# A change to a kernel

A Trainium2 kernel in raw Bass. Each change is traced through the code before it is run; then its result is given, and at the end why.

## The inputs

The reference program's inputs, by name, type and shape:

~~~text
L0_attn_x: float32 [8, 2048, 256]
L0_attn_Wqkv: float32 [256, 768]
L0_attn_bqkv: float32 [768]
L0_attn_Wg: float32 [256, 682]
L0_attn_bg: float32 [682]
L0_attn_Wu: float32 [256, 682]
L0_attn_bu: float32 [682]
L0_attn_Wd: float32 [682, 256]
L0_attn_bd: float32 [256]
L0_attn_g1: float32 [256]
L0_attn_b1: float32 [256]
L0_attn_g2: float32 [256]
L0_attn_b2: float32 [256]
L0_ffn_weight: float32 [256, 256]
~~~

## The kernel

This version passes the check below. Parts that the changes do not touch are left out, as marked.

~~~python
from contextlib import ExitStack
import concourse.bass as bass
from concourse import mybir
P = 128
D = 256
DC = D // P
H = 682
HF = H // P
# ... lines 9 to 14 stand in the diff
PAIRS = TILES // 2
GROUPS = BATCH * SEQ // TOK
GPB = SEQ // TOK
LEAD = GPB + 1
KVW = D + 2
LN_EPS = 1e-5
# ... lines 21 to 23 left out
HRING = 3
# ... lines 25 to 32 left out
def steps(text):
    return [(name, int(n)) for name, n in (step.split() for step in text.split(","))]
LATE_D = 4
TENSOR_JOBS = steps("""
    Q 0, K 0, D 4, Q 1, KV 0, K 1, KV 1, D 5, K 2, K 3, G 0, U 0, G 1, U 1, G 2, B 0, N 0, N 1, U 2,
    N 2, B 1, N 3, G 3, D 0, D 1, U 3, G 4, XK 0, TX 0, U 4, XK 1, TX 1, XK 2, XK 3, GU 5, D 2,
# ... lines 39 to 46 left out
VECTOR_STEPS = steps("""
    a_stats 0, zT_low 0, zT_low 1, q_elu 0, kv_bias 0, k_add 0, k_add 1, q_elu 1, kv_bias 1,
    kv_low 0, k_add 2, k_max 0, ffn_rows 0, k_max 1, kv_low 1, ffn_rows 1, q_low 0, ffn_rows 2,
    ffn_rows 3, q_low 1, k_add 3, last_stats 0, h_rows 0, h_rows 1, h_low 0, last_shift 0, h_low 1,
    attn 0, attn 1, k_low 0, k_max 2, h_rows 2, attn 2, h_low 2, a_norm 0, attn 3, k_low 1,
    q_aggregate 0, k_max 3, k_low 2, k_low 3, h_rows 3, attn_norm 0, h_low 3, xT_low 0, h_rows 4,
    xT_low 1, h_low 4, h_rows 5, h_low 5""")
GPSIMD_STEPS = steps("""
# ... lines 55 to 61 stand in the diff
    zT_high 0, zT_high 1, silu_gate 0, h_high 0, silu_gate 1, last_rows 0, h_high 1, last_rows 1,
    silu_gate 2, last_rows 2, h_high 2, last_rows 3, silu_gate 3, h_high 3, silu_gate 4, h_high 4,
    silu_gate 5, h_high 5""")
END_VECTOR = steps("""
    zT_low 0, zT_low 1, ffn_rows 0, ffn_rows 1, ffn_rows 2, ffn_rows 3, last_stats 0, h_rows 0,
    last_shift 0, h_low 0, h_rows 1, h_low 1, h_rows 2, h_low 2, h_rows 3, h_low 3, h_rows 4, h_low 4,
    h_rows 5, h_low 5""")
# ... lines 69 to 75 stand in the diff
    K 0, K 1, setup_bias_0 1, setup_bias_1 1, K 2, setup_bias_2 2, K 3, warm 0, warm 1, XK 0,
    setup_transposes 3, TX 0, TX 1, XK 1, XK 2, setup_sum 1, XK 3""")
FILL_SCALAR = steps("""
    setup_row_0 1, setup_abs 0, k_exp 0, k_exp 1, k_high 0, setup_d_high 2, setup_row_2 2, k_exp 2,
# ... lines 80 to 86 stand in the diff
    xn_low 0, a_rstd 0, xn_low 1, sum_k 0, sum_k 1, sum_k 2, setup_d_low 2, sum_k 3""")
def order_of(i, fill, steady, end, drain=()):
    return fill if i + 1 < 0 else steady if i < GROUPS - 1 else end if i < GROUPS else drain or end
def schedule(i):
    a, q, f = i + LEAD, i + 1, i
    jobs = []
    def add(kind, g, n):
        if 0 <= g < GROUPS or kind == "warm":
            jobs.append((kind, g, n))
    if a == 0:
        for n in range(FIRST_WARM):
            add("warm", -1, n)
        add("TX", 0, 0)
        add("TX", 0, 1)
    for kind, n in order_of(i, FILL_JOBS, TENSOR_JOBS, END_JOBS):
        if kind.startswith("setup_"):
            if n == a:
                add(kind, a, 0)
        elif kind != "KV" or q % GPB == 0:
# ... lines 106 to 112 stand in the diff
JOBS = [j for i in ITERATIONS for j in schedule(i) if j[0] not in OWN_BANK + SETUP_JOBS]
WARMS = [j for j in JOBS if j[0] == "warm"]
NUMBER = {j: n for n, j in enumerate(JOBS)}
def build_kernel(nc, x, wqkv, bqkv, wg, bg, wu, bu, wd, bd, g1, b1, g2, b2, wt, out):
    f32, f32r = mybir.dt.float32, mybir.dt.float32r
    ALU, ACT = mybir.AluOpType, mybir.ActivationFunctionType
    x_v = x.rearrange("b s d -> (b s) d").rearrange("(g t p) d -> g p t d", t=TILES, p=P)
    out_v = out.rearrange("b s d -> (b s) d").rearrange("(g t p) d -> g p t d", t=TILES, p=P)
    def row(v):
        return v.rearrange("(a n) -> a n", a=1)
    ctx = ExitStack()
    with ctx:
        def sb(name, shape, dt=f32):
            return ctx.enter_context(nc.sbuf_tensor(name, shape, dt))
        def sem(name):
            return ctx.enter_context(nc.semaphore(name))
        ident = sb("ident", [P, P])
# ... lines 130 to 135 stand in the diff
        NGU = (2 * HF + 1) * P
# ... lines 137 to 143 stand in the diff
        bq = sb("bq", [P, DC])
        bq1 = sb("bq1", [P, DC])
        nbq = sb("nbq", [P, DC])
        g1c = sb("g1c", [P, DC])
        b1c = sb("b1c", [P, DC])
        hb = sb("hb", [P, 2 * HC])
        hb0 = sb("hb0", [P, 2 * HC])
        hb1 = sb("hb1", [P, 2 * HC])
# ... lines 152 to 184 left out
        hs = sb("hs", [P, 2, TOK])
        h_h = sb("h_h", [P, HRING, TOK], f32r)
        h_l = sb("h_l", [P, HRING, TOK], f32r)
        ht = sb("ht", [P, TOK], f32r)
        rstd2 = sb("rstd2", [P, TILES])
        nmr2 = sb("nmr2", [P, TILES])
        bank = [ctx.enter_context(nc.psum_tensor(f"bank{n}", [P, 512], f32)) for n in range(RING)]
        xk_bank = ctx.enter_context(nc.psum_tensor("xk_bank", [P, 512], f32))
# ... lines 193 to 198 stand in the diff
        s_xa = [sem(f"s_xa{n}") for n in range(2)]
        s_xq = [sem(f"s_xq{n}") for n in range(3)]
        s_out = [sem(f"s_out{n}") for n in range(RZ)]
# ... lines 202 to 211 stand in the diff
        def job_bank(kind, g, n):
            return bank[NUMBER[kind, g, n] % RING]
        def hidden(g, c):
            return job_bank("U", g, c) if c < HF else hs[:, (HC * g + c) % 2, :]
        def freed(kind, g, n):
            return {
# ... lines 218 to 220 left out
                "B": ("sg", PAIRS * g + n + 1), "G": ("S", HC * g + n + 1),
                "warm": ("warm", WARMS.index((kind, g, n)) + 1 if kind == "warm" else 0),
                "U": ("hl", HC * g + n + 1), "GU": ("h", HC * g + n + 1),
            }[kind]
        bias_line = xq[:, 1:3, :, :].rearrange("p a t d -> p (a t d)")[0:1, 0:NGU]
        b1w = nc.dram_tensor("b1w", (NGU,), f32, kind="Internal").ap()
        ROW_PARTS = [slice(at, min(at + 512, NGU)) for at in range(0, NGU, 512)]
        block = ctx.enter_context(nc.Block())
        xk = hs[:, 0, :].rearrange("p (c n) -> p c n", c=DC)
        raw_qk = qp
        raw_t = hs
        rz_row = rz[:, :, :, :].rearrange("p a t d -> p (a t d)")
        raw_all = rz_row[:, 0:DC * NGU].rearrange("p (c n) -> p c n", c=DC)
        raw_gu, raw_tail = raw_all[:, :, 0:2 * HF * P], raw_all[:, :, 2 * HF * P:NGU]
        raw_d = sg[:, :, :, :].rearrange("p a t d -> p (a t) d")
# ... lines 236 to 244 left out
        def _(eng):
# ... lines 246 to 253 left out
            def rows(v):
                return v.rearrange("(c p) n -> p c n", p=P)
            load_xa(0)
            eng.dma_start(raw_qk[:, :, :], rows(wqkv[:, 0:2 * D])).then_inc(s_w["qk"], 16)
            eng.dma_start(raw_t[:, :, 0:D], rows(wt)).then_inc(s_w["t"], 16)
            eng.dma_start(bk1b[:, :], row(bqkv[D:2 * D]).to_broadcast([P, D])).then_inc(s_w["bk"], 16)
            load_xa(1)
            eng.wait_ge(s_clear, 3)
            for dst, v in ((bvb[:, :], bqkv[2 * D:3 * D]), (g1b[:, :], g1), (g2b[:, :], g2), (b2b[:, :], b2)):
                eng.dma_start(dst, row(v).to_broadcast([P, D])).then_inc(s_vec, 16)
            with nc.allow_non_contiguous_dma(reason="a few vectors as columns"):
                for dst, v in ((bq[:, :], bqkv[0:D]), (g1c[:, :], g1), (b1c[:, :], b1)):
                    eng.dma_start(dst, v.rearrange("(c p) -> p c", p=P)).then_inc(s_vec, 16)
                for at, v in ((0, bg), (HC, bu)):
# ... lines 268 to 282 stand in the diff
                a, q, last = i + LEAD, i + 1, i - 1
                if i == -1:
                    eng.wait_ge(S["w_row"], len(ROW_PARTS))
                    eng.dma_start(row(b1w), bias_line).then_inc(s_b1w, 16)
                    eng.wait_ge(s_b1w, 16)
                    load_xq(1)
                    load_xq(2)
                    with nc.allow_non_contiguous_dma(reason="a few vectors as columns"):
                        for n, tail in ((0, 0), (1, UT)):
                            eng.dma_start(hb1[:, n * HC:n * HC + HF],
# ... lines 293 to 300 stand in the diff
                    eng.wait_ge(S["o"], TILES * (last + 1))
                    eng.dma_start(out_v[last], rz[:, last % RZ, :, :]).then_inc(s_out[last % RZ], 16)
                if 3 <= q + 1 < GROUPS:
                    load_xq(q + 1)
            eng.wait_ge(S["o_last"], FIRST_OUT)
            eng.dma_start(out_v[last][:, 0:FIRST_OUT, :], rz[:, last % RZ, 0:FIRST_OUT, :])\
               .then_inc(s_out[last % RZ], 16)
            eng.wait_ge(S["o_last"], TILES)
            eng.dma_start(out_v[last][:, FIRST_OUT:TILES, :], rz[:, last % RZ, FIRST_OUT:TILES, :])\
               .then_inc(s_out_rest, 16)
            for n in range(RZ):
                eng.wait_ge(s_out[n], 16 * len(range(n, GROUPS, RZ)))
            eng.wait_ge(s_out_rest, 16)
        @block.gpsimd
# ... lines 315 to 321 stand in the diff
            eng.memset(one_zero[:, 0:1], 1.0).then_inc(s_cst, 1)
            eng.memset(one_zero[:, 1:2], 0.0).then_inc(s_cst, 1)
            eng.memset(ht[:, :].bitcast(f32), 1.0).then_inc(s_cst, 1)
# ... lines 325 to 330 stand in the diff
                    eng.wait_ge(S["xr"], TILES * (g - LN0 + 1))
                if k == 1:
                    eng.wait_ge(S["z"], TILES * g)
                if k == 2 and g:
                    eng.wait_ge(S["nm2"], g)
                    eng.wait_ge(S["n2"], TILES * g)
                eng.tensor_tensor(dst, ve[:, k, :], neg_half[:, 0:1].to_broadcast([P, TILES]),
                                  ALU.pow).then_inc(S[f"rs{k}"], 1)
            def xn_low(g, p):
# ... lines 340 to 342 left out
                t = slice(2 * p, 2 * p + 2)
                eng.tensor_tensor(xn_l[:, t, :], xn[:, t, :], xn_h[:, t, :].bitcast(f32),
                                  ALU.subtract).then_inc(S["xl"], 1)
            def sum_k(g, t):
                n, slot = TILES * g + t, (g // GPB) % 2
                eng.wait_ge(S["kp"], n + 1)
                if g % GPB == 0 and t == 0:
                    if g >= 2 * GPB:
                        eng.wait_ge(S["KV"], DC * (g // GPB - 1))
                    eng.tensor_copy(ksum[:, slot, :], kp[:, n % KP, :]).then_inc(S["ks"], 1)
                else:
                    eng.wait_ge(S["ks"], n)
                    eng.tensor_tensor(ksum[:, slot, :], ksum[:, slot, :], kp[:, n % KP, :],
                                      ALU.add).then_inc(S["ks"], 1)
            def each_tile(v):
                return v[:, :].unsqueeze(1).to_broadcast([P, TILES, D])
            def last_gain(g, t):
                if g < GROUPS - 1:
                    row_ = rz[:, g % RZ, t, :]
                    eng.wait_ge(S["n2"], TILES * g + t + 1)
                    eng.tensor_tensor(row_, row_, g2b[:, :], ALU.mult).then_inc(S["a"], 1)
            def last_offset(g, t):
                if g < GROUPS - 1:
                    row_ = rz[:, g % RZ, t, :]
                    eng.wait_ge(S["a"], TILES * g + t + 1)
                    eng.tensor_tensor(row_, row_, b2b[:, :], ALU.add).then_inc(S["b"], 1)
            def last_gate(g, t):
                if g < GROUPS - 1:
# ... lines 371 to 373 left out
                    eng.tensor_tensor(row_, row_, sg[:, g % SG, t, :], ALU.mult).then_inc(S["c"], 1)
            def last_add(g, t):
                if g < GROUPS - 1:
                    row_ = rz[:, g % RZ, t, :]
                    eng.wait_ge(S["c"], TILES * g + t + 1)
                    eng.tensor_tensor(row_, row_, xq[:, g % 3, t, :], ALU.add).then_inc(S["o"], 1)
            def end_terms(g, _):
# ... lines 381 to 383 left out
                eng.tensor_tensor(spare, sg[:, g % SG, :, :], each_tile(b2b), ALU.mult).then_inc(S["bs"], 1)
                eng.wait_ge(S["bs"], 1)
                eng.tensor_tensor(sg[:, g % SG, :, :], sg[:, g % SG, :, :], each_tile(g2b), ALU.mult)\
                   .then_inc(S["gs"], 1)
                eng.tensor_tensor(xq[:, g % 3, :, :], xq[:, g % 3, :, :], spare, ALU.add).then_inc(S["xb"], 1)
            def z_g1(g, t):
                row_ = rz[:, g % RZ, t, :]
                eng.wait_ge(S["TZ"], PAIRS * g + t // 2 + 1)
# ... lines 392 to 397 stand in the diff
                                  ALU.subtract).then_inc(S["w_dl"], 1)
            rstd(0, 0, rstd0[:, 0, :])
# ... lines 400 to 406 stand in the diff
                    "q_rstd": (q, lambda g, _: rstd(1, g, rstd1[:, :])),
                    "last_rstd": (last, lambda g, _: rstd(2, g, rstd2[:, :])), "setup_d_low": (a, setup_d_low)})
        @block.scalar
        def _(eng):
            def act(out_, in_, func, name, **kw):
                return eng.activation(out_, in_, func, **kw).then_inc(S[name], 1)
            def xn_high(g, p):
                t = slice(2 * p, 2 * p + 2)
# ... lines 415 to 418 left out
            def xT_high(g, p):
# ... lines 420 to 422 left out
                act(xT_h[:, g % XT, :, p * D:(p + 1) * D],
                    job_bank("TX", g, p)[:, :].rearrange("p (c n) -> p c n", c=DC), ACT.Copy, "xTh")
# ... lines 425 to 438 left out
            def q_exp(g, c):
# ... lines 440 to 444 left out
                act(qp[:, c, :], job_bank("Q", g, c)[:, :], ACT.Relu, "mQ", scale=-1.0, bias=nbq[:, c:c + 1])
# ... lines 446 to 463 left out
            def last_rows(g, t):
                if g < GROUPS - 1:
                    eng.wait_ge(S["nm2"], g + 1)
                    act(rz[:, g % RZ, t, :], rz[:, g % RZ, t, :], ACT.Identity, "n2",
                        scale=rstd2[:, t:t + 1], bias=nmr2[:, t:t + 1])
            def zT_high(g, p):
                eng.wait_ge(S["TZ"], PAIRS * g + p + 1)
                if g:
                    eng.wait_ge(S["GU"], g)
# ... lines 473 to 479 stand in the diff
                else:
                    eng.wait_ge(S["GU"], g + 1)
                    src = job_bank("GU", g, c)
                if n >= 2:
# ... lines 484 to 494 stand in the diff
                    if m >= HRING:
                        gb, cb = divmod(m - HRING, HF)
                        eng.wait_ge(S["D"], HC * gb + cb + 1)
                    dst = h_h[:, m % HRING, :]
# ... lines 499 to 505 stand in the diff
                    eng.wait_ge(S["XK"], TILES * (g + GPB))
                    if g == 0:
                        eng.wait_ge(S["w_ternT"], 1)
                    if g:
                        eng.wait_ge(S["KV"], DC * (g // GPB))
                        eng.wait_ge(S["h"], HC * (g - 1))
                    act(xk, xk_bank[:, :].rearrange("p (c n) -> p c n", c=DC), ACT.Copy, "xk")
            def kv_high(g, c):
                if g % GPB == 0:
                    eng.wait_ge(S["kv"], DC * (g // GPB) + c + 1)
                    if g:
                        eng.wait_ge(S["N"], TILES * g)
                    act(kv_h[:, c, :], job_bank("KV", g, c)[:, 0:KVW], ACT.Copy, "kvh")
            def silu_tern(g, p):
                eng.wait_ge(S["B"], PAIRS * g + p + 1)
# ... lines 521 to 534 stand in the diff
                act(wqk_h[:, :, 0:D], raw_qk[:, :, 0:D], ACT.Copy, "w_qkh")
            def setup_abs():
                eng.wait_ge(s_w["t"], 16)
                act(raw_t[:, :, D:2 * D], raw_t[:, :, 0:D], ACT.Abs, "w_abs", accum_out=tscale[:, 2:3])
            def row_copy(n):
                eng.wait_ge(S["w_b1w"], n + 1)
# ... lines 541 to 547 stand in the diff
            xn_high(0, 0)
            xn_high(0, 1)
            xT_high(0, 0)
            xT_high(0, 1)
            for i in ITERATIONS:
                a, q, f, last = i + LEAD, i + 1, i, i - 1
                run_steps(order_of(i, FILL_SCALAR, SCALAR_STEPS, END_SCALAR), {
# ... lines 555 to 562 left out
                    "xn_high": (a + 1, xn_high), "last_rows": (last, last_rows)})
        @block.vector
        def _(eng):
            def stats(k, g, t, rows):
# ... lines 567 to 569 left out
                eng.bn_stats(st[:, k, t, :], rows).then_inc(S[f"bn{k}"], 1)
            def aggregate(k, g):
# ... lines 572 to 579 left out
                eng.tensor_scalar(ve[:, k, :], mv[:, k, :, 1], LN_EPS, None, ALU.add)\
                   .then_inc(S[f"ve{k}"], 1)
            def a_stats(g, _=0):
# ... lines 583 to 586 left out
            def a_norm(g, _=0):
# ... lines 588 to 591 left out
                for t in range(TILES):
                    eng.tensor_scalar(xn[:, t, :], xa[:, g % 2, t, :], mv[:, 0, t, 0:1],
                                      rstd0[:, g % LN0, t:t + 1], ALU.subtract, ALU.mult).then_inc(S["xn"], 1)
                if g >= LN0:
                    eng.wait_ge(S["xr"], TILES * (g - LN0 + 1))
                eng.scalar_tensor_tensor(out=nmr0[:, g % LN0, :], in0=mv[:, 0, :, 0], scalar=-1.0,
                                         in1=rstd0[:, g % LN0, :], op0=ALU.mult, op1=ALU.mult).then_inc(S["nm0"], 1)
            def xT_low(g, p):
                eng.wait_ge(S["xTh"], PAIRS * g + p + 1)
                cols = slice(p * D, (p + 1) * D)
                eng.tensor_tensor(xT_l[:, g % XT, :, cols],
                                  job_bank("TX", g, p)[:, :].rearrange("p (c n) -> p c n", c=DC),
                                  xT_h[:, g % XT, :, cols].bitcast(f32), ALU.subtract).then_inc(S["xTl"], 1)
            def k_add(g, t):
# ... lines 606 to 609 left out
                eng.tensor_tensor(kp[:, n % KP, :], job_bank("K", g, t)[:, 0:D], bk1b[:, :],
                                  ALU.add).then_inc(S["k1"], 1)
            def k_max(g, t):
# ... lines 613 to 616 left out
            def k_low(g, t):
                n = TILES * g + t
                eng.wait_ge(S["kph"], n + 1)
                eng.tensor_tensor(kp_l[:, t, :], kp[:, n % KP, :], kp_h[:, t, :].bitcast(f32),
                                  ALU.subtract).then_inc(S["kpl"], 1)
            def q_elu(g, c):
                n = DC * g + c
                eng.wait_ge(S["eQ"], n + 1)
                eng.scalar_tensor_tensor(out=qp[:, c, :], in0=job_bank("Q", g, c)[:, :],
                                         scalar=bq1[:, c:c + 1], in1=qp[:, c, :],
                                         op0=ALU.add, op1=ALU.max).then_inc(S["qp"], 1)
            def q_low(g, c):
                eng.wait_ge(S["qph"], DC * g + c + 1)
                eng.tensor_tensor(qp_l[:, c, :], qp[:, c, :], qp_h[:, c, :].bitcast(f32),
                                  ALU.subtract).then_inc(S["qpl"], 1)
            def attn(g, t):
                n, num = TILES * g + t, job_bank("N", g, t)
                eng.wait_ge(S["N"], n + 1)
                eng.tensor_scalar(den[:, n % 2, 0:1], num[:, D:D + 1], ATTN_EPS, None, ALU.add)\
# ... lines 636 to 640 left out
                eng.scalar_tensor_tensor(out=rz[:, g % RZ, t, :], in0=num[:, 0:D],
                                         scalar=den[:, n % 2, 1:2], in1=rz[:, g % RZ, t, :],
                                         op0=ALU.mult, op1=ALU.add).then_inc(S["r"], 1)
                eng.wait_ge(S["r"], n + 1)
                stats(1, g, t, rz[:, g % RZ, t, :])
            def attn_norm(g, _=0):
# ... lines 647 to 649 left out
                eng.scalar_tensor_tensor(out=nmr1[:, :], in0=mv[:, 1, :, 0], scalar=-1.0,
                                         in1=rstd1[:, :], op0=ALU.mult, op1=ALU.mult).then_inc(S["nm1"], 1)
            def zT_low(g, p):
                eng.wait_ge(S["zTh"], PAIRS * g + p + 1)
                cols = slice(p * D, (p + 1) * D)
                eng.tensor_tensor(zT_l[:, :, cols],
# ... lines 656 to 679 stand in the diff
                row_ = rz[:, g % RZ, t, :]
                eng.tensor_tensor(row_, d_bank[t // 2][:, (t % 2) * D:(t % 2 + 1) * D], row_,
                                  ALU.add).then_inc(S["r2"], 1)
            def last_stats(g, _=0):
                for t in range(TILES):
                    eng.wait_ge(S["r2"], TILES * g + t + 1)
                    stats(2, g, t, rz[:, g % RZ, t, :])
                aggregate(2, g)
            def last_shift(g, _=0):
                if g < GROUPS - 1:
                    eng.wait_ge(S["rs2"], g + 1)
                    if g:
                        eng.wait_ge(S["n2"], TILES * g)
                    eng.scalar_tensor_tensor(out=nmr2[:, :], in0=mv[:, 2, :, 0], scalar=-1.0,
                                             in1=rstd2[:, :], op0=ALU.mult, op1=ALU.mult).then_inc(S["nm2"], 1)
            def end_rows(g, _=0):
                eng.wait_ge(S["ag2"], TILES * (g + 1))
                eng.wait_ge(S["gs"], 1)
                for t in range(TILES):
                    row_ = rz[:, g % RZ, t, :]
                    eng.scalar_tensor_tensor(out=row_, in0=row_, scalar=mv[:, 2, t, 0:1], in1=sg[:, g % SG, t, :],
                                             op0=ALU.subtract, op1=ALU.mult).then_inc(S["a_last"], 1)
                eng.wait_ge(S["rs2"], g + 1)
                eng.wait_ge(S["xb"], 1)
                for t in range(TILES):
                    row_ = rz[:, g % RZ, t, :]
                    eng.wait_ge(S["a_last"], t + 1)
                    eng.scalar_tensor_tensor(out=row_, in0=row_, scalar=rstd2[:, t:t + 1], in1=xq[:, g % 3, t, :],
                                             op0=ALU.mult, op1=ALU.add).then_inc(S["o_last"], 1)
            def kv_bias(g, c):
                if g % GPB == 0:
                    eng.wait_ge(S["KV"], DC * (g // GPB) + c + 1)
                    kv = job_bank("KV", g, c)
                    eng.scalar_tensor_tensor(out=kv[:, 0:D], in0=bvb[:, :], scalar=kv[:, D:D + 1],
                                             in1=kv[:, 0:D], op0=ALU.mult, op1=ALU.add).then_inc(S["kv"], 1)
            def kv_low(g, c):
                if g % GPB == 0:
                    eng.wait_ge(S["kvh"], DC * (g // GPB) + c + 1)
                    eng.tensor_tensor(kv_l[:, c, :], job_bank("KV", g, c)[:, 0:KVW],
                                      kv_h[:, c, :].bitcast(f32), ALU.subtract).then_inc(S["kvl"], 1)
            def setup_bk():
                eng.wait_ge(s_w["bk"], 16)
                eng.tensor_scalar(bk1b[:, :], bk1b[:, :], 1.0, None, ALU.add).then_inc(S["w_bk"], 1)
            def setup_qk_low(half):
                w = slice(half * D, (half + 1) * D)
                eng.wait_ge(S["w_qkh"], 2 - half)
                eng.tensor_tensor(wqk_l[:, :, w], raw_qk[:, :, w], wqk_h[:, :, w].bitcast(f32),
                                  ALU.subtract).then_inc(S["w_qkl"], 1)
            def setup_bq():
                eng.wait_ge(s_vec, 16 * VECTORS)
                eng.tensor_scalar(bq1[:, :], bq[:, :], 1.0, None, ALU.add).then_inc(S["w_bq1"], 1)
                eng.tensor_scalar(nbq[:, :], bq[:, :], -1.0, None, ALU.mult).then_inc(S["w_bq1"], 1)
            def setup_ternary():
                eng.wait_ge(S["w_sum"], 1)
                eng.tensor_scalar(tscale[:, 1:2], d_bank[1][:, 0:1], 1.0 / (D * D), SCALE_EPS,
                                  ALU.mult, ALU.max).then_inc(S["w_scale"], 1)
                eng.wait_ge(S["w_scale"], 1)
                eng.tensor_scalar(tscale[:, 0:1], tscale[:, 1:2], 0.5, None, ALU.mult)\
                   .then_inc(S["w_half"], 1)
                eng.wait_ge(S["w_half"], 1)
                eng.tensor_scalar(raw_t[:, :, D:2 * D], raw_t[:, :, 0:D], -1.0, tscale[:, 0:1],
                                  ALU.mult, ALU.is_gt).then_inc(S["w_neg"], 1)
                eng.wait_ge(S["w_neg"], 1)
                eng.scalar_tensor_tensor(out=raw_t[:, :, 0:D], in0=raw_t[:, :, 0:D], scalar=tscale[:, 0:1],
                                         in1=raw_t[:, :, D:2 * D], op0=ALU.is_gt, op1=ALU.subtract)\
                   .then_inc(S["w_tern"], 1)
            def setup_ternary_parts():
                eng.wait_ge(S["w_ternT"], 1)
                eng.tensor_copy(tern[:, :, :], d_bank[1][:, :].rearrange("p (c n) -> p c n", c=DC))\
                   .then_inc(S["w_tern_r"], 1)
            def setup_hidden_biases():
                eng.wait_ge(s_vec, 16 * VECTORS)
# ... lines 752 to 769 stand in the diff
            setup_bk()
            a_norm(0)
            setup_qk_low(1)
            xT_low(0, 0)
            xT_low(0, 1)
# ... lines 775 to 781 stand in the diff
                    "q_low": (q, q_low), "k_max": (a, k_max), "k_low": (a, k_low), "kv_bias": (q, kv_bias),
                    "kv_low": (q, kv_low), "ffn_rows": (last, ffn_rows),
                    "h_rows": (f, h_rows), "attn": (q, attn), "h_low": (f, h_low), "a_norm": (a + 1, a_norm),
                    "q_aggregate": (q, lambda g, _: aggregate(1, g)), "last_stats": (last, last_stats),
                    "attn_norm": (q, attn_norm), "last_shift": (last, last_shift),
                    "end_rows": (last, end_rows), "xT_low": (a + 1, xT_low)})
# ... lines 788 to 791 left out
        def _(eng):
            def products(dst, pairs, name, first=True, last=True, **kw):
                for n, (left, right) in enumerate(pairs):
                    ins = eng.matmul(dst, left, right, start=first and n == 0,
                                     stop=last and n == len(pairs) - 1, **kw)
                if name:
                    ins.then_inc(S[name], 1)
            def x_parts(g, t):
                s = slice(t * P, (t + 1) * P)
                return [(xT_h[:, g % XT, c, s], xT_l[:, g % XT, c, s]) for c in range(DC)]
            def transposes(dst, src, p, name):
                for c in range(DC):
                    for t in range(2):
                        ins = eng.transpose(dst[:, c * D + t * P:c * D + (t + 1) * P],
                                            src[:, 2 * p + t, c * P:(c + 1) * P], ident[:, :])
                ins.then_inc(S[name], 1)
            def TX(g, p, dst):
                eng.wait_ge(S["xn"], TILES * g + 2 * p + 2)
                transposes(dst, xn, p, "TX")
            def TZ(g, p, dst):
                eng.wait_ge(S["z"], TILES * g + 2 * p + 2)
                transposes(dst, rz[:, g % RZ, :, :], p, "TZ")
            def K(g, t, dst):
# ... lines 815 to 817 left out
                w = slice(D, 2 * D)
                products(dst[:, 0:D], [
                    pair for c, (xh, xl) in enumerate(x_parts(g, t))
                    for pair in parts3(xh, xl, wqk_h[:, c, w], wqk_l[:, c, w])], "K")
            def B(g, p, dst):
                if g == 0 and p == 0:
                    eng.wait_ge(S["w_tern_r"], 1)
                for t in range(2):
                    products(dst[:, t * D:(t + 1) * D],
                             [(part, tern[:, c, :]) for c, parts in enumerate(x_parts(g, 2 * p + t))
                              for part in parts], "B" if t else None)
            def Q(g, c, dst):
# ... lines 830 to 832 left out
                w = slice(c * P, (c + 1) * P)
                products(dst[:, :], [
# ... lines 835 to 837 left out
            def XK(g, t):
# ... lines 839 to 843 left out
                for c in range(DC):
                    w = slice(c * P, (c + 1) * P)
                    products(xk_bank[:, c * D:(c + 1) * D],
                             parts3(xn_h[:, t, w], xn_l[:, t, w], kp_h[:, t, :], kp_l[:, t, :]),
                             "XK" if c == DC - 1 else None, first=n == 0 and c == 0,
                             last=n == of - 1, skip_group_check=True)
            def KV(g, c, dst):
# ... lines 851 to 853 left out
                if g == 0:
                    eng.wait_ge(s_w["v"], 16)
                w = slice(c * P, (c + 1) * P)
                products(dst[:, 0:D], [(xk[:, k, w], wv[:, k, :]) for k in range(DC)], None)
                products(dst[:, D:KVW], [(ksum[:, batch % 2, w], one_zero[:, :])], "KV")
            def N(g, t, dst):
                eng.wait_ge(S["qpl"], DC * (g + 1))
                eng.wait_ge(S["kvl"], DC * (g // GPB + 1))
                s = slice(t * P, (t + 1) * P)
                products(dst[:, 0:KVW], [
                    pair for c in range(DC)
                    for pair in parts3(qp_h[:, c, s], qp_l[:, c, s], kv_h[:, c, :], kv_l[:, c, :])], "N")
            def gate_or_up(g, at, dst, name):
                eng.wait_ge(S["zTl"], PAIRS * (g + 1))
                if g == 0 and at == 0:
                    eng.wait_ge(S["w_gul"], 2)
                w = slice(at, at + P)
                products(dst[:, :], [
                    pair for k in range(DC)
                    for pair in parts3(wgu_h[:, k, w], wgu_l[:, k, w], zT_h[:, k, :], zT_l[:, k, :])], name)
            def G(g, c, dst):
                gate_or_up(g, c * P, dst, "G")
            def U(g, c, dst):
                gate_or_up(g, (HF + c) * P, dst, "G")
            def GU(g, c, dst):
                gate_or_up(g, 2 * HF * P, dst, "GU")
            def Dn(g, c):
                eng.wait_ge(S["hl"], HC * g + c + 1)
                if c == 0:
# ... lines 883 to 901 stand in the diff
                w = ROW_PARTS[n]
                products(d_bank[n % 2][0:1, 0:w.stop - w.start],
                         [(b1c[:, k:k + 1], raw_all[:, k, w]) for k in range(DC)], "w_b1w")
            def warm(g, n, dst):
                products(dst[:, :], [(ht[:, 0:P], ht[:, :])] * WARM_PRODUCTS, "warm")
            def setup_sum():
                eng.wait_ge(S["w_abs"], 1)
                eng.wait_ge(S["w_row"], 2)
                eng.matmul(d_bank[1][:, 0:1], ones[:, :], tscale[:, 2:3], start=True, stop=True)\
                   .then_inc(S["w_sum"], 1)
            def setup_transposes():
                eng.wait_ge(S["w_tern"], 1)
# ... lines 914 to 917 left out
                ins.then_inc(S["w_ternT"], 1)
            run = {"TX": TX, "TZ": TZ, "K": K, "B": B, "Q": Q, "KV": KV, "N": N, "G": G, "U": U, "GU": GU,
# ... lines 920 to 956 left out
~~~

## The check

Each version is built for the chip and then run in the instruction-level simulator with its race detector on. The run must end, and the outputs must be finite and agree with the reference within bounds. A version can fail by a data race, a semaphore race, a deadlock, NaN or inf, wrong values, a read of memory that it has not written, or a refusal by the build. The simulator fills memory that was never written with NaN and refuses most reads of bytes that still belong to an earlier tile.

## Change 1, to the kernel above

~~~diff
--- before.py
+++ after.py
@@ -9,6 +9,10 @@
 HT = H - HF * P
 HC = HF + 1
 UT = 64
+MAIN = 32
+REM = HT - MAIN
+TH = MAIN + 3 * REM
+BIAS = UT + TH
 BATCH, SEQ = 8, 2048
 TOK = 512
 TILES = TOK // P
@@ -55,7 +59,7 @@
     z_g1 0, z_g1 1, xn_low 0, xn_low 1, z_g1 2, z_g1 3, sum_k 0, sum_k 1, last_rstd 0, a_rstd 0,
     last_gain 0, last_offset 0, last_gate 0, last_gain 1, last_offset 1, sum_k 2, last_gate 1,
     last_gain 2, last_offset 2, last_gate 2, last_add 0, last_add 1, q_rstd 0, last_add 2,
-    last_gain 3, last_offset 3, last_gate 3, last_add 3, sum_k 3""")
+    last_gain 3, last_offset 3, last_gate 3, last_add 3, sum_k 3, tail_again 0, tail_again 1""")
 END_JOBS = steps("""
     D 4, D 5, G 0, U 0, G 1, U 1, G 2, D 0, U 2, G 3, D 1, U 3, G 4, D 2, U 4, GU 5, D 3""")
 END_SCALAR = steps("""
@@ -69,7 +73,8 @@
 END_GPSIMD = steps("""
     z_g1 0, z_g1 1, z_g1 2, z_g1 3, end_terms 0, last_rstd 0, last_gain 0, last_offset 0, last_gate 0,
     last_add 0, last_gain 1, last_offset 1, last_gate 1, last_add 1, last_gain 2, last_offset 2,
-    last_gate 2, last_add 2, last_gain 3, last_offset 3, last_gate 3, last_add 3""")
+    last_gate 2, last_add 2, last_gain 3, last_offset 3, last_gate 3, last_add 3, tail_again 0,
+    tail_again 1""")
 DRAIN_VECTOR = steps("""
     ffn_rows 0, ffn_rows 1, ffn_rows 2, ffn_rows 3, last_stats 0, end_rows 0""")
 FILL_JOBS = steps("""
@@ -80,7 +85,7 @@
     k_exp 3, k_high 1, k_high 2, xT_high 0, k_high 3, xT_high 1, setup_gu_high_1 3, setup_row_1 1,
     setup_gu_high_0 0, xn_high 0, setup_q_high 0, xn_high 1""")
 FILL_VECTOR = steps("""
-    a_stats 0, k_add 0, k_add 1, k_add 2, k_max 0, setup_gu_low_0 2, setup_ternary 3, setup_bq 2,
+    a_stats 0, k_add 0, k_add 1, k_add 2, k_max 0, setup_d_bias 1, setup_gu_low_0 2, setup_ternary 3, setup_bq 2,
     k_add 3, k_low 0, k_max 1, a_norm 0, k_max 2, k_max 3, k_low 1, k_low 2, xT_low 0, k_low 3,
     xT_low 1, setup_q_low 0, setup_ternary_parts 3, setup_gu_low_1 3""")
 FILL_GPSIMD = steps("""
@@ -106,7 +111,9 @@
             add(kind, {"K": a, "warm": a, "XK": a, "TX": a + 1, "G": f, "U": f, "GU": f,
                        "D": f - 1 if n >= LATE_D else f}.get(kind, q), n)
     return jobs
-VECTORS = 11
+VECTORS = 15
+GU_LOADS = 10
+D_LOADS = 11
 ITERATIONS = range(-LEAD, GROUPS + 1)
 SETUP_JOBS = ("setup_bias_0", "setup_bias_1", "setup_bias_2", "setup_sum", "setup_transposes")
 OWN_BANK = ("D", "XK")
@@ -130,6 +137,8 @@
         ones = sb("ones", [P, P])
         one_zero = sb("one_zero", [P, 2])
         neg_half = sb("neg_half", [P, 1])
+        less_h = sb("less_h", [P, 1])
+        less_w = sb("less_w", [P, 1])
         wqk_h = sb("wqk_h", [P, DC, 2 * D], f32r)
         wqk_l = sb("wqk_l", [P, DC, 2 * D], f32r)
         tern = sb("tern", [P, DC, D], f32r)
@@ -137,7 +146,7 @@
         wgu_h = sb("wgu_h", [P, DC, NGU], f32r)
         wgu_l = sb("wgu_l", [P, DC, NGU], f32r)
         wd_h = sb("wd_h", [P, HC, D], f32r)
-        wd_l = sb("wd_l", [P, HC, D], f32r)
+        wd_l = sb("wd_l", [P, HF, D], f32r)
         wv = sb("wv", [P, DC, D])
         bvb = sb("bvb", [P, D])
         bk1b = sb("bk1b", [P, D])
@@ -193,6 +202,7 @@
         d_bank = [ctx.enter_context(nc.psum_tensor(f"d_bank{n}", [P, 512], f32)) for n in range(2)]
         s_w = {n: sem("s_load_" + n) for n in ("qk", "t", "bk", "gu", "d", "v")}
         s_clear = sem("s_clear")
+        s_mask = sem("s_mask")
         s_vec = sem("s_vec")
         s_b1w = sem("s_b1w")
         s_hb1 = sem("s_hb1")
@@ -202,10 +212,10 @@
         s_out_rest = sem("s_out_rest")
         s_cst = sem("s_cst")
         names = ("warm w_bq1 w_bk w_qkh w_qkl w_abs w_sum w_scale w_half "
-                 "w_neg w_tern w_ternT w_tern_r w_b1w w_row w_hb w_guh w_gul w_dh w_dl w_dt "
+                 "w_neg w_tern w_ternT w_tern_r w_b1w w_row w_hb w_guh w_gul w_db w_dh w_dl w_dt "
                  "bn0 ag0 ve0 rs0 xn nm0 xh xl TX xTh xTl K k1 mK eK kp kph kpl ks XK xk KV kv kvh kvl "
                  "Q mQ eQ qp qph qpl N d1 d2 xr r bn1 ag1 ve1 rs1 nm1 z TZ zTh zTl zg B sg "
-                 "G GU S h hh hl D r2 bn2 ag2 ve2 rs2 nm2 n2 a b c o bs gs xb a_last o_last").split()
+                 "G GU S h hh hl ha D r2 bn2 ag2 ve2 rs2 nm2 n2 a b c o bs gs xb a_last o_last").split()
         S = {n: sem("s_" + n) for n in names}
         def parts3(hi_l, lo_l, hi_r, lo_r):
             return ((hi_l, hi_r), (lo_l, hi_r), (hi_l, lo_r))
@@ -268,15 +278,23 @@
                     eng.dma_start(hb0[:, at:at + HF], v[0:HF * P].rearrange("(c p) -> p c", p=P)).then_inc(s_vec, 16)
                     eng.dma_start(hb0[0:HT, at + HF:at + HC],
                                   v[HF * P:H].rearrange("(c p) -> p c", c=1)).then_inc(s_vec, 16)
+                    for to in (HT, HT + REM):
+                        eng.dma_start(hb0[to:to + REM, at + HF:at + HC],
+                                      v[HF * P + MAIN:H].rearrange("(c p) -> p c", c=1)).then_inc(s_vec, 16)
             eng.dma_start(raw_gu[:, :, 0:HF * P], rows(wg[:, 0:HF * P])).then_inc(s_w["gu"], 16)
             eng.dma_start(raw_gu[:, :, HF * P:2 * HF * P], rows(wu[:, 0:HF * P])).then_inc(s_w["gu"], 16)
-            eng.dma_start(raw_tail[:, :, 0:HT], rows(wg[:, HF * P:H])).then_inc(s_w["gu"], 16)
-            eng.dma_start(raw_tail[:, :, UT:UT + HT], rows(wu[:, HF * P:H])).then_inc(s_w["gu"], 16)
+            for at, w in ((0, wg), (UT, wu)):
+                eng.dma_start(raw_tail[:, :, at:at + MAIN], rows(w[:, HF * P:HF * P + MAIN])).then_inc(s_w["gu"], 16)
+                for to in range(at + MAIN, at + TH, REM):
+                    eng.dma_start(raw_tail[:, :, to:to + REM], rows(w[:, HF * P + MAIN:H])).then_inc(s_w["gu"], 16)
             eng.dma_start(raw_d[:, 0:HF, :], rows(wd[0:HF * P, :])).then_inc(s_w["d"], 16)
-            for at in (0, UT):
-                eng.dma_start(raw_d[at:at + HT, HF, :], wd[HF * P:H, :]).then_inc(s_w["d"], 16)
-            eng.dma_start(raw_d[HT:HT + 1, HF, :], row(bd)).then_inc(s_w["d"], 16)
-            eng.dma_start(raw_d[HT + 1:HT + 2, HF, :], row(b1)).then_inc(s_w["d"], 16)
+            for at in (0, MAIN, UT):
+                eng.dma_start(raw_d[at:at + MAIN, HF, :], wd[HF * P:HF * P + MAIN, :]).then_inc(s_w["d"], 16)
+            for at in range(UT + MAIN, BIAS, REM):
+                eng.dma_start(raw_d[at:at + REM, HF, :], wd[HF * P + MAIN:H, :]).then_inc(s_w["d"], 16)
+            for at in (BIAS, BIAS + 1):
+                eng.dma_start(raw_d[at:at + 1, HF, :], row(bd)).then_inc(s_w["d"], 16)
+                eng.dma_start(raw_d[at:at + 1, HC, :], row(b1)).then_inc(s_w["d"], 16)
             eng.dma_start(wv[:, :, :], rows(wqkv[:, 2 * D:3 * D])).then_inc(s_w["v"], 16)
             load_xq(0)
             for i in ITERATIONS:
@@ -293,8 +311,8 @@
                                           b1w[n * HF * P:(n + 1) * HF * P].rearrange("(c p) -> p c", p=P))\
                                .then_inc(s_hb1, 16)
                             at = 2 * HF * P + tail
-                            eng.dma_start(hb1[0:HT, n * HC + HF:(n + 1) * HC],
-                                          b1w[at:at + HT].rearrange("(c p) -> p c", p=HT)).then_inc(s_hb1, 16)
+                            eng.dma_start(hb1[0:TH, n * HC + HF:(n + 1) * HC],
+                                          b1w[at:at + TH].rearrange("(c p) -> p c", p=TH)).then_inc(s_hb1, 16)
                 if a + 2 < GROUPS:
                     load_xa(a + 2)
                 if 0 <= last < GROUPS - 1:
@@ -315,7 +333,7 @@
         def _(eng):
             eng.memset(hb0[:, :], 0.0).then_inc(s_clear, 1)
             eng.memset(raw_tail, 0.0).then_inc(s_clear, 1)
-            eng.memset(raw_d[:, HF, :], 0.0).then_inc(s_clear, 1)
+            eng.memset(raw_d[:, HF:HC + 1, :], 0.0).then_inc(s_clear, 1)
             eng.memset(ident[:, :], 0.0).then_inc(s_cst, 1)
             eng.memset(ones[:, :], 1.0).then_inc(s_cst, 1)
             eng.memset(neg_half[:, :], -0.5).then_inc(s_cst, 1)
@@ -325,6 +343,19 @@
             eng.wait_ge(s_cst, 6)
             eng.affine_select(out=ident[:, :], in_=ident[:, :], compare_op=ALU.not_equal, fill=1.0,
                               base=0, pattern=[[-1, P]], channel_multiplier=1).then_inc(s_cst, 1)
+            for n, (mask, tests, rows_) in enumerate((
+                    (less_w, ((ALU.is_ge, BIAS - REM, 1), (ALU.not_equal, BIAS, 1)), slice(MAIN, UT)),
+                    (less_h, ((ALU.is_ge, BIAS - 2 * REM, 1), (ALU.is_ge, BIAS - REM - 1, -1)), slice(UT, UT + MAIN)))):
+                if n:
+                    eng.wait_ge(s_mask, 4 * n)
+                eng.memset(mask[:, :], -1.0).then_inc(s_mask, 1)
+                for k, (op, at, way) in enumerate(tests):
+                    eng.wait_ge(s_mask, 4 * n + k + 1)
+                    eng.affine_select(out=mask[:, :], in_=mask[:, :], compare_op=op, fill=0.0, base=-way * at,
+                                      pattern=[[0, 1]], channel_multiplier=way).then_inc(s_mask, 1)
+                eng.wait_ge(s_mask, 4 * n + 3)
+                eng.memset(mask[rows_, :], -1.0).then_inc(s_mask, 1)
+            eng.wait_ge(s_mask, 8)
             def rstd(k, g, dst):
                 eng.wait_ge(S[f"ve{k}"], g + 1)
                 if k == 0 and g >= LN0:
@@ -392,6 +423,15 @@
                 if g == 0:
                     eng.wait_ge(s_vec, 16 * VECTORS)
                 eng.tensor_tensor(row_, row_, g1b[:, :], ALU.mult).then_inc(S["zg"], 1)
+            def tail_again(g, n):
+                eng.wait_ge(S["h"], HC * (g + 1))
+                if g:
+                    eng.wait_ge(S["D"], HC * g)
+                if n:
+                    eng.wait_ge(S["ha"], 2 * g + 1)
+                eng.tensor_copy(ht[n * MAIN:(n + 1) * MAIN, :], hs[0:MAIN, (HC * g + HF) % 2, :]).then_inc(S["ha"], 1)
+                if n:
+                    eng.wait_ge(S["ha"], 2 * (g + 1))
             def setup_d_low():
                 eng.wait_ge(S["w_dh"], 1)
                 eng.tensor_tensor(wd_l[:, 0:HF, :], raw_d[:, 0:HF, :], wd_h[:, 0:HF, :].bitcast(f32),
@@ -400,7 +440,7 @@
             for i in ITERATIONS:
                 a, q, f, last = i + LEAD, i + 1, i, i - 1
                 run_steps(order_of(i, FILL_GPSIMD, GPSIMD_STEPS, END_GPSIMD), {
-                    "xn_low": (a, xn_low), "sum_k": (a, sum_k), "z_g1": (f, z_g1), "last_gain": (last, last_gain), "last_offset": (last, last_offset),
+                    "xn_low": (a, xn_low), "sum_k": (a, sum_k), "z_g1": (f, z_g1), "tail_again": (f, tail_again), "last_gain": (last, last_gain), "last_offset": (last, last_offset),
                     "last_gate": (last, last_gate), "last_add": (last, last_add),
                     "end_terms": (f, end_terms),
                     "a_rstd": (a + 1, lambda g, _: rstd(0, g, rstd0[:, g % LN0, :])),
@@ -473,7 +513,7 @@
                 act(zT_h[:, :, p * D:(p + 1) * D],
                     job_bank("TZ", g, p)[:, :].rearrange("p (c n) -> p c n", c=DC), ACT.Copy, "zTh")
             def silu_gate(g, c):
-                n, rows = HC * g + c, P if c < HF else HT
+                n, rows = HC * g + c, P if c < HF else TH
                 if c < HF:
                     eng.wait_ge(S["G"], 2 * (HF * g + c) + 1)
                     src = job_bank("G", g, c)
@@ -484,11 +524,12 @@
                     eng.wait_ge(S["h"], n - 1)
                 if c == 1 and g:
                     eng.wait_ge(S["hl"], HC * g)
+                    eng.wait_ge(S["ha"], 2 * g)
                 if c == 0 and (g + 1) % GPB == 0 and g + 1 < GROUPS:
                     eng.wait_ge(S["KV"], DC * ((g + 1) // GPB + 1))
                 act(hs[0:rows, n % 2, :], src[0:rows, :], ACT.Silu, "S", bias=hb[0:rows, c:c + 1])
             def h_high(g, c):
-                n, rows = HC * g + c, P if c < HF else HT
+                n, rows = HC * g + c, P if c < HF else TH
                 eng.wait_ge(S["h"], n + 1)
                 if c < HF:
                     m = HF * g + c
@@ -499,7 +540,7 @@
                 else:
                     if g:
                         eng.wait_ge(S["D"], HC * g)
-                    dst = ht[0:rows, :]
+                    dst = ht[UT:UT + rows, :]
                 act(dst, hidden(g, c)[0:rows, :], ACT.Copy, "hh")
             def xk_copy(g, _):
                 if g % GPB == 0:
@@ -521,14 +562,14 @@
                 if g == 0:
                     eng.wait_ge(S["w_dl"], 1)
                 if g == 1:
-                    eng.wait_ge(S["w_dt"], 2)
+                    eng.wait_ge(S["w_dt"], 1)
                 if g >= SG:
                     eng.wait_ge(S["c"], TILES * (g - SG) + 2 * p + 2)
                 act(sg[:, g % SG, 2 * p:2 * p + 2, :],
                     job_bank("B", g, p)[:, :].rearrange("p (t n) -> p t n", t=2),
                     ACT.Silu, "sg", scale=tscale[:, 1:2])
             def gu_high(c):
-                eng.wait_ge(s_w["gu"], 16 * 4)
+                eng.wait_ge(s_w["gu"], 16 * GU_LOADS)
                 eng.wait_ge(s_vec, 16 * VECTORS)
                 act(wgu_h[:, c, :], raw_all[:, c, :], ACT.Copy, "w_guh", scale=g1c[:, c:c + 1])
             def setup_q_high():
@@ -541,7 +582,7 @@
                 w = ROW_PARTS[n]
                 act(bias_line[:, w], d_bank[n % 2][0:1, 0:w.stop - w.start], ACT.Copy, "w_row")
             def setup_d_high():
-                eng.wait_ge(s_w["d"], 16 * 5)
+                eng.wait_ge(S["w_db"], 1)
                 act(wd_h[:, :, :], raw_d[:, 0:HC, :], ACT.Copy, "w_dh")
             eng.wait_ge(s_w["qk"], 16)
             act(wqk_h[:, :, D:2 * D], raw_qk[:, :, D:2 * D], ACT.Copy, "w_qkh")
@@ -656,24 +697,29 @@
                                   job_bank("TZ", g, p)[:, :].rearrange("p (c n) -> p c n", c=DC),
                                   zT_h[:, :, cols].bitcast(f32), ALU.subtract).then_inc(S["zTl"], 1)
             def h_rows(g, c):
-                n, rows = HC * g + c, P if c < HF else HT
+                n, rows = HC * g + c, P if c < HF else TH
                 if c < HF:
                     eng.wait_ge(S["G"], 2 * (HF * g + c + 1))
                     up = job_bank("U", g, c)[:, :]
                 else:
-                    up = job_bank("GU", g, c)[UT:UT + HT, :]
+                    up = job_bank("GU", g, c)[UT:UT + TH, :]
                 eng.wait_ge(S["S"], n + 1)
                 eng.scalar_tensor_tensor(out=hidden(g, c)[0:rows, :], in0=up,
                                          scalar=hb[0:rows, HC + c:HC + c + 1],
                                          in1=hs[0:rows, n % 2, :], op0=ALU.add, op1=ALU.mult)\
                    .then_inc(S["h"], 1)
             def h_low(g, c):
-                n, rows = HC * g + c, P if c < HF else HT
+                n, rows = HC * g + c, P if c < HF else TH
                 eng.wait_ge(S["hh"], n + 1)
-                hi, lo = ((h_h[:, (HF * g + c) % HRING, :], h_l[:, (HF * g + c) % HRING, :]) if c < HF
-                          else (ht[0:rows, :], ht[UT:UT + rows, :]))
-                eng.tensor_tensor(lo, hidden(g, c)[0:rows, :], hi.bitcast(f32),
-                                  ALU.subtract).then_inc(S["hl"], 1)
+                if c < HF:
+                    slot = (HF * g + c) % HRING
+                    eng.tensor_tensor(h_l[:, slot, :], hidden(g, c)[:, :], h_h[:, slot, :].bitcast(f32),
+                                      ALU.subtract).then_inc(S["hl"], 1)
+                else:
+                    part = ht[UT:UT + TH, :]
+                    eng.scalar_tensor_tensor(out=part, in0=part.bitcast(f32), scalar=less_h[UT:UT + TH, 0:1],
+                                             in1=hidden(g, c)[0:TH, :], op0=ALU.mult, op1=ALU.add)\
+                       .then_inc(S["hl"], 1)
             def ffn_rows(g, t):
                 eng.wait_ge(S["D"], HC * (g + 1))
                 eng.wait_ge(S["zg"], TILES * g + t + 1)
@@ -752,18 +798,24 @@
                 eng.wait_ge(s_hb1, 16 * 4)
                 eng.tensor_tensor(cols(hb)[:, :, 0:HF], cols(hb1)[:, :, 0:HF],
                                   cols(hb0)[:, :, 0:HF], ALU.add).then_inc(S["w_hb"], 1)
-                eng.tensor_tensor(cols(hb)[0:HT, :, HF:HC], cols(hb1)[0:HT, :, HF:HC],
-                                  cols(hb0)[0:HT, :, HF:HC], ALU.add).then_inc(S["w_hb"], 1)
+                eng.tensor_tensor(cols(hb)[0:TH, :, HF:HC], cols(hb1)[0:TH, :, HF:HC],
+                                  cols(hb0)[0:TH, :, HF:HC], ALU.add).then_inc(S["w_hb"], 1)
             def setup_gu_low(c):
                 eng.wait_ge(S["w_guh"], c + 1)
                 eng.scalar_tensor_tensor(out=wgu_l[:, c, :], in0=raw_all[:, c, :], scalar=g1c[:, c:c + 1],
                                          in1=wgu_h[:, c, :].bitcast(f32), op0=ALU.mult, op1=ALU.subtract)\
                    .then_inc(S["w_gul"], 1)
+            def setup_d_bias():
+                low = slice(UT + MAIN, P)
+                eng.wait_ge(s_w["d"], 16 * D_LOADS)
+                eng.tensor_tensor(raw_d[low, HF, :], raw_d[low, HF, :], raw_d[low, HC, :], ALU.add)\
+                   .then_inc(S["w_db"], 1)
             def setup_d_tail():
                 eng.wait_ge(S["w_dh"], 1)
-                eng.memset(wd_l[UT:P, HF, :].bitcast(f32), 0.0).then_inc(S["w_dt"], 1)
-                eng.tensor_tensor(wd_l[0:UT, HF, :], raw_d[0:UT, HF, :], wd_h[0:UT, HF, :].bitcast(f32),
-                                  ALU.subtract).then_inc(S["w_dt"], 1)
+                eng.wait_ge(s_mask, 8)
+                eng.scalar_tensor_tensor(out=wd_h[:, HF, :], in0=wd_h[:, HF, :].bitcast(f32),
+                                         scalar=less_w[:, 0:1], in1=raw_d[:, HF, :], op0=ALU.mult, op1=ALU.add)\
+                   .then_inc(S["w_dt"], 1)
             def cols(t):
                 return t[:, 0:2 * HC].rearrange("p (a c) -> p a c", a=2)
             a_stats(0)
@@ -775,7 +827,7 @@
             for i in ITERATIONS:
                 a, q, f, last = i + LEAD, i + 1, i, i - 1
                 run_steps(order_of(i, FILL_VECTOR, VECTOR_STEPS, END_VECTOR, DRAIN_VECTOR), {
-                    "setup_q_low": (a, lambda: setup_qk_low(0)), "setup_bq": (a, setup_bq),
+                    "setup_d_bias": (a, setup_d_bias), "setup_q_low": (a, lambda: setup_qk_low(0)), "setup_bq": (a, setup_bq),
                     "setup_gu_low_0": (a, lambda: setup_gu_low(0)), "setup_gu_low_1": (a, lambda: setup_gu_low(1)),
                     "setup_ternary": (a, setup_ternary), "setup_ternary_parts": (a, setup_ternary_parts),
                     "zT_low": (f, zT_low), "a_stats": (a + 1, a_stats), "q_elu": (q, q_elu), "k_add": (a, k_add),
@@ -883,19 +935,21 @@
                     eng.wait_ge(S["r2"], TILES * g)
                     if g == 0:
                         eng.wait_ge(S["w_dl"], 1)
-                        eng.wait_ge(S["w_dt"], 2)
+                        eng.wait_ge(S["w_dt"], 1)
+                if c == HF:
+                    eng.wait_ge(S["ha"], 2 * (g + 1))
                 slot = (HF * g + c) % HRING
                 for t in range(TILES):
                     s = slice(t * P, (t + 1) * P)
                     if c < HF:
                         pairs = parts3(h_h[:, slot, s], h_l[:, slot, s], wd_h[:, c, :], wd_l[:, c, :])
                     else:
-                        pairs = ((ht[:, s], wd_h[:, c, :]), (ht[:, s], wd_l[:, c, :]))
+                        pairs = ((ht[:, s], wd_h[:, c, :]),)
                     products(d_bank[t // 2][:, (t % 2) * D:(t % 2 + 1) * D],
                              pairs, "D" if t == TILES - 1 else None, first=c == 0 and t % 2 == 0,
                              last=c == HC - 1, skip_group_check=True)
             def bias_row(n):
-                eng.wait_ge(s_w["gu"], 16 * 4)
+                eng.wait_ge(s_w["gu"], 16 * GU_LOADS)
                 eng.wait_ge(s_vec, 16 * VECTORS)
                 if n >= 2:
                     eng.wait_ge(S["w_row"], n - 1)
~~~

### Trace

1. The diff, hunk by hunk.
 - Constants: H=682, HF=5, HC=6, HT=42, UT=64; new MAIN=32, REM=10, TH=62, BIAS=126.
 - Schedules: `tail_again` 0 and 1 at the end of `GPSIMD_STEPS` and `END_GPSIMD`; `setup_d_bias 1` in FILL_VECTOR.
 - Counts: VECTORS 15, GU_LOADS 10, D_LOADS 11.
 - Buffers: `less_h`, `less_w` [P,1]; `wd_l` shrinks to HF chunks. Semaphores: `s_mask`, `w_db`, `ha`.
 - Sync DMAs: extra copies of the ten remainder rows in `hb0`, `raw_tail`, `raw_d`; `bd` and `b1` at partitions 126 and 127; `hb1` tail of 62 rows.
 - GpSimd: wider clear of `raw_d`, mask construction, `tail_again`.
 - Scalar: tail rows 62, `h_high` writes `ht[64:126]`, new waits in `silu_gate` and `setup_d_high`, changed wait counts in `silu_tern` and `gu_high`.
 - Vector: `h_rows`, `h_low`, hidden biases, `setup_d_bias`, `setup_d_tail`.
 - TensorE: `Dn` tail is one product per tile; new `ha` wait.

2. DMA counts. The vectors are 4 + 3 + 2*(2+2) = 15, which is VECTORS. The gate/up loads are 2 + 2*(1 + 3), since `range(32, 62, 10)` gives 32, 42, 52; that is 10. The down loads are 1 + 3 (at 0, 32, 64) + 3 (96, 106, 116) + 4 = 11. All three constants close.

3. Are all bytes of `raw_d` chunks 5 and 6 written before use? `eng.memset(raw_d[:, HF:HC + 1, :], 0.0)` is the third clear, and the sync queue passes `s_clear` 3 before these loads. Chunk 5 holds main rows at 0-31, 32-63, 64-95, the remainder at 96-105, 106-115, 116-125, and `bd` at 126-127. Chunk 6 holds `b1` at 126-127 and zeros elsewhere. `setup_d_bias` adds partitions 96-127 after `16 * D_LOADS`; both inputs start at 96. `setup_d_high` waits `w_db` 1. Whether `sg` has seven chunks depends on SG, whose value is left out.

4. Masks. `less_w` starts at -1; the first select keeps p-116 >= 0, the second fills 0 at 126, and the memset restores 32-63. Result: -1 on 32-63, 116-125 and 127. `less_h` keeps p >= 106 and 115-p >= 0, then sets 64-95: -1 on 64-95 and 106-115. `s_mask` runs 1, 2, 3, 4 for n=0, then the wait for 4 and 5, 6, 7, 8. Each in-place select waits for its predecessor. This closes on `eng.wait_ge(s_mask, 8)`.

5. Does the tail product have the right arithmetic? `setup_d_tail` forms `less_w * wd_h + raw_d`: low parts where the mask is -1, rounded values elsewhere. The intended `ht` holds high h at 0-31 and 32-63, low h at 64-95, then high 96-105, low 106-115, high 116-125, ones at 126-127. Paired with the weights: hi*hi, hi*lo, lo*hi for main; hi*hi, lo*hi, hi*lo for the remainder; bias hi plus bias lo. The three terms of `parts3` appear once each, so one product suffices.

6. Hidden bias. `hb0` rows 0-41 come from the plain load and rows 42-51, 52-61 from the copies. `hb1` reads `b1w[1280:1342]` and `b1w[1344:1406]`, inside NGU=1408. Both `setup_hidden_biases` inputs start at partition 0. This closes.

7. `h_rows` for c=5. `up` is `job_bank("GU", g, c)[64:126, :]`, in PSUM. The scalar `hb[0:62]` and `in1=hs[0:62]` are in SBUF and both start at 0. Only one tensor input is in PSUM. The two SBUF operands agree, so it closes.

8. `h_high` for c=5. It reads `hs[0:62]` and writes `ht[64:126]`. This is one tensor input with a shifted output; the output range fits. For g=0 the earlier readers of `ht` are the warm products of the fill; later groups wait `D` at HC*g. The copy itself has no second tensor input.

9. `h_low` for c=5, g=0: 
 `part = ht[UT:UT + TH, :]`, 
 `in0=part.bitcast(f32), scalar=less_h[UT:UT + TH, 0:1], in1=hidden(g, c)[0:TH, :]`. 
 Where does each operand start? `in0` is SBUF at partition 64 and the scalar is SBUF at 64. `hidden` returns `job_bank("U", g, c) if c < HF else hs[:, (HC * g + c) % 2, :]`. With c=5, HF=5 the second arm holds: `hs[:, 1, :]`, allocated by `sb("hs", ...)`, so SBUF, starting at 0. The starts are 64, 64 and 0.

10. Could that be legal because only the output shifts? No; that was the old form, where `hi` was `ht[0:rows]` and `hidden` also started at 0, with only `lo` at 64. Now `hi` itself lives at 64 and is an input. The Trainium skill's VectorE page ("Two Vector instructions with no wait between them") states that the compiler back end compares the start partitions of the SBUF inputs, pointer scalar included, of `tensor_tensor`, `scalar_tensor_tensor` and a few more, and refuses the instruction with NCC_IBIR297 when they differ. This is a `scalar_tensor_tensor` with 64 against 0. The PSUM exemption that covers step 7 does not apply, because `hs` is SBUF. Every iteration with a valid f emits this instruction, whatever the timing.

11. `tail_again`. Group 0: waits `h` 6, copies `hs[0:32, 1, :]` to `ht[0:32]`, `ha`=1; n=1 waits 1, copies to `ht[32:64]`, `ha`=2, then waits 2. Group 1 waits `h` 12, `D` 6 and, for n=1, `ha` 3. `Dn` c=5 waits `ha` 2*(g+1). The partitions are disjoint from those of `h_high` and `h_low`. One input each, so no start comparison arises.

12. Reuse of `hs`. The tail slot is (6g+5)%2 = 1. Its next writer is `silu_gate` c=1 of group g+1, n=6(g+1)+1, also slot 1, which waits `hl` 6(g+1) and `ha` 2(g+1). Its readers are covered, so no race appears.

13. Cycle? `tail_again` of group g needs only `h` of g and `D` of g-1. The D jobs with n >= 4 run an iteration later on TensorE, and `tail_again` is last in its GpSimd iteration. The next `z_g1` follows without depending on the current group's late D, so the printed lines show no cycle.

14. `wd_l` and `sg`. `setup_d_low` writes only `wd_l[:, 0:HF]`; `Dn` reads `wd_l` only for c<5. `setup_d_tail` rewrites `wd_h[:, 5]` after `w_dh` 1, and `Dn` waits `w_dt` 1. `silu_tern` g=1 also waits `w_dt` 1, matching the single remaining increment. `less_h` is complete before `h_low`, since the Vector queue passed `s_mask` 8 in `setup_d_tail`.

15. Weighing. The counts, masks, tail arithmetic and ordering close on printed lines. The one fault is the c=5 `h_low`, whose SBUF inputs start at partitions 64 and 0. It is fixed by the operands and independent of the schedule, and is met at the build, before any run. The forecast is a refusal by the build.

Verdict before the run: the build refuses it (chance of passing: 4 in 100).

### Result

The version passed the check.

## Why change 1 passed

A near version failed with a data race:

~~~text
RaceCondition: Serialization hazard (Pool instruction with Q7 core 2 writing SBUF partitions 32-47 then Pool instruction with Q7 core 0 writing SBUF partitions 32-47): the earlier instruction is Pool instruction #73 and engine Pool is only synchronized with Pool instructions through #72 when the current instruction issues; two Q7 cores both reading, or both writing, the same 16 SBUF partitions at the same time can corrupt data and hang the Pool engine (seen on trn2 hardware). Make the Pool engine wait for the earlier instruction's completion before it issues the current one.
Earlier instruction:
[cut]
~~~

From that version to this one:

~~~diff
--- before.py
+++ after.py
@@ -428,5 +428,9 @@
                 if g:
                     eng.wait_ge(S["D"], HC * g)
+                if n:
+                    eng.wait_ge(S["ha"], 2 * g + 1)
                 eng.tensor_copy(ht[n * MAIN:(n + 1) * MAIN, :], hs[0:MAIN, (HC * g + HF) % 2, :]).then_inc(S["ha"], 1)
+                if n:
+                    eng.wait_ge(S["ha"], 2 * (g + 1))
             def setup_d_low():
                 eng.wait_ge(S["w_dh"], 1)
~~~

The easiest place to break is `tail_again 1` on the Pool queue: it reads `hs[0:MAIN, ...]` and writes `ht[32:64]`. The core map decides this. Q7 cores are counted from the operand's start partition, so core 0 writes 32-47 and core 1 writes 48-63. In a full-width Pool instruction starting at 0, core 2 writes 32-47.

The near version's message reports this clash: core 2, then core 0, both writing 32-47, with Pool synchronized only through #72 and the earlier instruction being #73. The later one is `tail_again 1`: the only other printed Pool instruction that starts at partition 32 is the `less_w` memset, whose `s_mask` waits the repair leaves unchanged. #73 is likely the full-width instruction before `tail_again 0`, such as `sum_k 3`; the message names neither. It cannot be `tail_again 0`, whose two cores write only 0-31.

`eng.wait_ge(S["ha"], 2 * g + 1)` waits for `tail_again 0`. The GPSIMD page says completion needs all eight cores, each taking instructions in turn, so earlier Pool work is finished too. The waits on `h` and `D` give no such order.

`eng.wait_ge(S["ha"], 2 * (g + 1))` guards the other side, before the next full-width instruction. Removing that wait alone was not run. The mask memsets at `mask[rows_, :]` have the same shape and are guarded by waits on `s_mask` before and after.

The trace in hindsight. Step 10 went wrong. It took NCC_IBIR297 from the VectorE page as certain for `in0=part.bitcast(f32)` at 64 against `in1=hidden(g, c)[0:TH, :]` at 0. The operands were read correctly, but the check's build accepted them. Page and result disagree, and the pass does not settle what that back end would do with it.

The same page's hang model was never applied. `h_low` has two SBUF tensor inputs in different quadrants. Its pointer scalar `less_h` at 64 and `in1` at 0 also differ, so by `hold_next` the next Vector instruction is held, and the model predicts no hang. Not run on a chip.

Step 11 closed the real risk with "One input each, so no start comparison arises". It quoted both `ha` waits without asking why a disjoint copy needs them. `ht[n * MAIN:(n + 1) * MAIN, :]` at n=1 starts at 32, which shifts the core map against the neighbouring 128-partition instructions. Step 4 read the `s_mask` waits only as ordering for in-place selects. Step 15 repeated the error of step 10 by calling `h_low` "the one fault" and forecasting a refusal, and it declared the ordering closed although no step had checked the Q7 cores.

To carry over. When a change adds a Pool instruction whose operand starts at a nonzero partition next to full-width ones, map Q7 cores from each operand's start and look for a completion wait before it and after it, even where the data are disjoint.
